# A change to a kernel

A Trainium2 kernel in raw Bass. Each change is traced through the code before it is run; then its result is given, and at the end why.

## The inputs

From the reference program:

~~~python
kernel_name = 'mk_adj_resnorm_d2_adj_r2_16d374'
_drawn_inputs = setup_inputs
def setup_inputs(seed: int=0):
    np.random.seed(seed)
    _w = jnp.asarray
    def _rec_inputs():
        import jax
        import jax.numpy as jnp
        _gk = jax.random.key(seed)
        x = -9.806e-05 + 1 * jax.random.normal(jax.random.fold_in(_gk, 1), (8192, 64), jnp.float32)
        _w = (1.0 + jnp.arange(8192, dtype=jnp.float32)) ** (-0.5)
        _w = _w / _w.mean()
        _pij = jnp.clip(0.000488281 * _w[:, None] * _w[None, :], 0.0, 1.0)
        _a = jax.random.uniform(jax.random.fold_in(_gk, 2), (8192, 8192)) < _pij
        adj = _a.astype(jnp.int32)
        return (x, adj)
    x, adj = _rec_inputs()
    def _L0_gnn_setup():
        import jax, jax.numpy as jnp
        import numpy as np
        ALPHA = 0.2
        MASK_VAL = -9000000000000000.0
        key = jax.random.key(seed)
        k1, k2, k3 = jax.random.split(key, 3)
        N, D = (4096, 64)
        h = jax.random.normal(k1, (N, D), dtype=jnp.float32)
        adj = jax.random.randint(k2, (N, N), 0, 2, dtype=jnp.int32)
        a = jax.random.normal(k3, (2 * D, 1), dtype=jnp.float32) * (1.414 / np.sqrt(D))
        return {'h': h, 'adj': adj, 'a': a}
    _L0_gnn_all = _L0_gnn_setup()
    _L0_gnn_in = {k: v for k, v in _L0_gnn_all.items() if k in ('a',)}
    del _L0_gnn_all
    def _L1_gnn_setup():
        import jax, jax.numpy as jnp
        import numpy as np
        N = 4096
        F_IN = 64
        F_OUT = 64
        NEG_SLOPE = 0.01
        MASK_FILL = -1000000000000.0
        key = jax.random.key(seed)
        k1, k2, k3, k4 = jax.random.split(key, 4)
        x = jax.random.normal(k1, (N, F_IN), dtype=jnp.float32)
        adj_matrix = jax.random.randint(k2, (N, N), 0, 2, dtype=jnp.int32)
        W = jax.random.normal(k3, (F_IN, F_OUT), dtype=jnp.float32) * (1.0 / np.sqrt(F_IN))
        a = jax.random.normal(k4, (2 * F_IN, 1), dtype=jnp.float32) * (1.0 / np.sqrt(2 * F_IN))
        return {'x': x, 'adj_matrix': adj_matrix, 'W': W, 'a': a}
    _L1_gnn_all = _L1_gnn_setup()
    _L1_gnn_in = {k: v for k, v in _L1_gnn_all.items() if k in ('W', 'a')}
    del _L1_gnn_all
    return {'x': x, 'adj': adj, 'L0_gnn_a': _L0_gnn_in['a'], 'L1_gnn_W': _L1_gnn_in['W'], 'L1_gnn_a': _L1_gnn_in['a']}
def setup_inputs(seed=0):
    import zlib
    import numpy as np
    out = dict(_drawn_inputs(seed))
    spreads = {}
    factors = {}
    for name, (base, spread) in spreads.items():
        noise = np.random.default_rng([zlib.crc32(name.encode()), seed]).standard_normal(out[name].shape)
        drawn = base * np.exp(spread * noise) if base else spread * noise
        out[name] = jnp.asarray(drawn.astype(out[name].dtype))
    for name, factor in factors.items():
        out[name] = (out[name] * factor).astype(out[name].dtype)
    return out
~~~

## The kernel

This version passes the check below.

~~~python
import numpy as np
import concourse.bass as bass
from concourse import mybir
from contextlib import ExitStack
FP32 = mybir.dt.float32
BF16 = mybir.dt.bfloat16
FP16 = mybir.dt.float16
INT16 = mybir.dt.int16
UINT16 = mybir.dt.uint16
INT32 = mybir.dt.int32
ALU = mybir.AluOpType
ACT = mybir.ActivationFunctionType
AX = mybir.AxisListType
P = 128
N = 8192
F = 64
FE = F + 1
BLOCKS = N // P
GROUPS = 8
GB = BLOCKS // GROUPS
GN = GB * P
JB = 4
BATCHES = BLOCKS // JB
UNROLL = 4
QUADS = BATCHES // UNROLL
CONSTS = 8 * 16
PARTS_PER_QUAD = GROUPS // QUADS
PARTS = 3
HALF = GB // 2
BANK = 512
HUGE = 2.0 ** 100
PLUS_BITS = 0x3C00
EPS = 1e-5
SLOPES = (0.2, 0.01)
ADJ_SLOTS, S1_SLOTS, S2_SLOTS = 4, 2, 4
SLOTS = (S1_SLOTS, S2_SLOTS)
LB = GROUPS * BATCHES
LAYER_FREES = 2 + 2 * GROUPS
SUM_AFTER = 0
ROOT_AFTER_XT = 5
ELU_AFTER, ROOT_AFTER = 6, 10
FREE = 1
FINISH_STEPS = (16, 17)
def build(nc, x_rows, x_cols, adj_t, a0_row, a0, a1, w, w_t, out):
    ctx = ExitStack()
    def sb(name, shape, dt=FP32):
        return ctx.enter_context(nc.sbuf_tensor(name, shape, dt))
    def sem(name):
        return ctx.enter_context(nc.semaphore(name))
    with ctx:
        x_sb = sb("x_sb", [P, BLOCKS, F])
        h_sb = sb("h_sb", [P, BLOCKS, FE])
        hs_sb = sb("hs_sb", [P, BLOCKS, 2, PARTS, FE], BF16)
        u_row = sb("u_row", [P, N])
        adj_sb = sb("adj_sb", [P, ADJ_SLOTS, JB, GN], BF16)
        sign_sb = sb("sign_sb", [P, S2_SLOTS, JB, GN], FP16)
        s1_sb = sb("s1_sb", [P, S1_SLOTS, JB, GN], BF16)
        s2_sb = sign_sb[:, :, :, :].bitcast(BF16)
        stage = sb("stage", [P, GB, 2, FE])
        stage_2 = sb("stage_2", [P, GB, 2, FE])
        num = stage_2[:, :, 0, :]
        tmp = stage_2[:, :, 1, :]
        xt_sb = s1_sb[:, :, :, :].rearrange("p k j i -> p (k j i)").bitcast(FP32)\
            .rearrange("p (c n) -> p c n", c=GROUPS)
        product = sign_sb[:, 2:4, :, :].rearrange("p k j i -> p (k j i)").bitcast(FP32)\
            .rearrange("p (b f) -> p b f", b=BLOCKS)
        hsum_group = sign_sb[:, 1, :, :].rearrange("p j i -> p (j i)").bitcast(FP32)[:, 0:GROUPS * FE]\
            .rearrange("p (c f) -> p c f", c=GROUPS)
        ident = sb("ident", [P, P])
        ones = sb("ones", [P, P])
        a_row = sb("a_row", [P, 2, F])
        a0_sb = sb("a0_sb", [P, 2])
        w_ext = sb("w_ext", [P, F + 2])
        a_wide = [sb("a0_wide", [P, P]), sb("a1_wide", [P, P])]
        a1_sb = sb("a1_sb", [F, 2])
        w_t_sb = sb("w_t_sb", [F, 2, F])
        uv = sb("uv", [P, BLOCKS, 2])
        v_huge = sb("v_huge", [P, BLOCKS])
        fac = sb("fac", [P, 4, BLOCKS])
        peak = sb("peak", [P, BLOCKS])
        vmax_part = sb("vmax_part", [P, 1])
        vmax_one = sb("vmax_one", [1, 1])
        vmax = sb("vmax", [P, 1])
        hsum_part = sb("hsum_part", [P, FE])
        hsum = sb("hsum", [P, FE])
        small = sb("small", [P, 6, GB])
        acc = ctx.enter_context(nc.psum_tensor("acc", [P, GB, BANK], FP32))
        consts_loaded = sem("consts_loaded")
        x_loaded = sem("x_loaded")
        xt_loaded = sem("xt_loaded")
        ident_made = sem("ident_made")
        adj_loaded = [sem(f"adj_loaded{i}") for i in range(ADJ_SLOTS)]
        w_projected = sem("w_projected")
        w_ready = sem("w_ready")
        xt_made = sem("xt_made")
        xt_copied = sem("xt_copied")
        u_made = sem("u_made")
        h_made = sem("h_made")
        v_ready = sem("v_ready")
        u_copied = sem("u_copied")
        h_copied = sem("h_copied")
        stat_in = sem("stat_in")
        stat_out = sem("stat_out")
        exp_in = sem("exp_in")
        exp_out = sem("exp_out")
        vector_step = sem("vector_step")
        parts_ready = sem("parts_ready")
        stage_filled = sem("stage_filled")
        part_made = sem("part_made")
        sign_ready = sem("sign_ready")
        adj_read = sem("adj_read")
        masks_ready = sem("masks_ready")
        masks_used = sem("masks_used")
        half_summed = sem("half_summed")
        first_copied = sem("first_copied")
        acc_free = sem("acc_free")
        mid_added = sem("mid_added")
        stage_read = sem("stage_read")
        elu_in = sem("elu_in")
        elu_out = sem("elu_out")
        norm_in = sem("norm_in")
        norm_ln = sem("norm_ln")
        norm_out = sem("norm_out")
        rows_ready = sem("rows_ready")
        out_sent = sem("out_sent")
        block = ctx.enter_context(nc.Block())
        def of_group(g):
            return bass.ds(g * GB, GB)
        sums = acc[:, :, 0:2 * PARTS * FE].rearrange("p b (s t f) -> p b s t f", s=2, t=PARTS)
        def u_banks(layer, c):
            first = 2 * (c % 4) if layer == 0 else 2 + 2 * (c % 2)
            return acc[:, first:first + 2, :]
        h_banks = acc[:, 6:8, :].rearrange("p r (m c) -> p r m c", m=HALF)
        @block.gpsimd
        def _(pool):
            pool.memset(ident[:, :], 0.0).then_inc(ident_made, 1)
            pool.wait_ge(ident_made, 1)
            pool.affine_select(out=ident[:, :], in_=ident[:, :], compare_op=ALU.not_equal, fill=1.0,
                               base=0, pattern=[[-1, P]], channel_multiplier=1).then_inc(ident_made, 1)
            def load(batch, k):
                pool.dma_start(adj_sb[:, k, :, :].rearrange("p j i -> p (j i)"),
                               adj_t[bass.ds(batch * P, P), :]).then_inc(adj_loaded[k], 16)
            pool.wait_ge(x_loaded, 16)
            pool.wait_ge(xt_loaded, 16)
            for layer in range(2):
                if layer == 0:
                    for k in range(ADJ_SLOTS):
                        load(k, k)
                with pool.Fori(1 - layer, LB // UNROLL) as q:
                    for k in range(UNROLL):
                        pool.wait_ge(adj_read, layer * LB + q * UNROLL + k + 1 - ADJ_SLOTS)
                        load(q * UNROLL + k, k)
        @block.sync
        def _(sp):
            for half in range(2):
                rows = slice(half * F, (half + 1) * F)
                sp.dma_start(a0_sb[rows, :], a0).then_inc(consts_loaded, 16)
                sp.dma_start(w_ext[rows, 0:F], w).then_inc(consts_loaded, 16)
                sp.dma_start(w_t_sb[:, half, :], w_t).then_inc(consts_loaded, 16)
            sp.dma_start(a1_sb[:, :], a1).then_inc(consts_loaded, 16)
            sp.dma_start(a_row[:, :, :].rearrange("p k f -> p (k f)"), a0_row.to_broadcast([P, 2 * F]))\
                .then_inc(consts_loaded, 16)
            sp.dma_start(x_sb[:, :, :], x_rows).then_inc(x_loaded, 16)
            with sp.Fori(0, GROUPS) as g:
                sp.wait_ge(rows_ready, FREE + GROUPS + g + 1)
                sp.dma_start(out[:, of_group(g), :], x_sb[:, of_group(g), :]).then_inc(out_sent, 16)
            sp.wait_ge(out_sent, 16 * GROUPS)
        @block.tensor
        def _(pe):
            pe.sem_inc(masks_used, S2_SLOTS)
            pe.wait_ge(consts_loaded, CONSTS)
            nc.tensor.matmul(acc[:, 7, 0:2], w_t_sb[:, :, :].rearrange("k r m -> k (r m)"), a1_sb[:, :],
                             start=True, stop=True).then_inc(w_projected, 1)
            pe.wait_ge(w_ready, 1)
            pe.wait_ge(ident_made, 2)
            def project_u(layer, c):
                for half in range(2):
                    rows = slice(half * F, (half + 1) * F)
                    ins = nc.tensor.matmul(u_banks(layer, c)[:, half, :], a_wide[layer][rows, :],
                                           xt_sb[rows, c, :], start=True, stop=True)
                ins.then_inc(u_made, 1)
            def transpose(c):
                pe.wait_ge(rows_ready, FREE + c + 1)
                for m in range(HALF):
                    ins = nc.tensor.transpose(
                        acc[:, c % 2, m * P:(m + 1) * P],
                        x_sb[:, c * GB + 2 * m:c * GB + 2 * m + 2, :].rearrange("p b f -> p (b f)"), ident[:, :])
                ins.then_inc(xt_made, 1)
            def project_h(c):
                for m in range(HALF):
                    for half in range(2):
                        rows = slice(half * F, (half + 1) * F)
                        ins = nc.tensor.matmul(h_banks[:, half, m, 0:F + 2], xt_sb[rows, c, m * P:(m + 1) * P],
                                               w_ext[rows, :], start=True, stop=True)
                ins.then_inc(h_made, 1)
            def prepare(layer):
                if layer == 0:
                    pe.wait_ge(xt_loaded, 16)
                    for c in range(GROUPS):
                        if c >= 4:
                            pe.wait_ge(u_copied, c - 3)
                        project_u(layer, c)
                else:
                    pe.wait_ge(acc_free, LAYER_FREES)
                    transpose(0)
                    transpose(1)
                    for c in range(GROUPS):
                        pe.wait_ge(xt_copied, c + 1)
                        if c >= 2:
                            pe.wait_ge(u_copied, GROUPS + c - 1)
                        project_u(layer, c)
                        if c >= 1:
                            pe.wait_ge(h_copied, 1 + c)
                        project_h(c)
                        if c + 2 < GROUPS:
                            transpose(c + 2)
                pe.wait_ge(stat_in, 2 * layer + 1)
                nc.tensor.transpose(acc[0:1, 0, 0:P], vmax_part[:, :], ident[:, :])
                nc.tensor.matmul(acc[:, 1, 0:FE], ones[:, :], hsum_part[:, :], start=True, stop=True)\
                    .then_inc(stat_out, 1)
                pe.wait_ge(stat_in, 2 * layer + 2)
                nc.tensor.matmul(acc[:, 0, P:P + 1], ones[0:1, :], vmax_one[:, :], start=True, stop=True)\
                    .then_inc(stat_out, 1)
            def quad(layer, g, q, first=False, last=False):
                for k in range(UNROLL):
                    batch = q * UNROLL + k
                    if k % 2 == 0:
                        pe.wait_ge(parts_ready, FREE + layer * GROUPS + PARTS_PER_QUAD * q + k // 2 + 1)
                    pe.wait_ge(masks_ready, layer * LB + g * BATCHES + batch + 1)
                    for b in range(GB):
                        if first and k == 0 and b % HALF == 0:
                            pe.wait_ge(acc_free, layer * LAYER_FREES + 2 * g + 1 + b // HALF)
                        for j in range(JB):
                            for s, mask in enumerate((s1_sb, s2_sb)):
                                ins = nc.tensor.matmul(
                                    acc[:, b, s * PARTS * FE:(s + 1) * PARTS * FE],
                                    mask[:, k % SLOTS[s], j, b * P:(b + 1) * P],
                                    hs_sb[:, bass.ds(batch * JB + j, 1), s, :, :].rearrange(
                                        "p o t f -> p (o t f)"),
                                    start=first and k == 0 and j == 0 and s == 0,
                                    stop=last and k == UNROLL - 1 and j == JB - 1 and s == 1,
                                    skip_group_check=True)
                        if last and k == UNROLL - 1 and b == HALF - 1:
                            ins.then_inc(half_summed, 1)
                    ins.then_inc(masks_used, 1)
            for layer in range(2):
                prepare(layer)
                with pe.Fori(0, GROUPS) as g:
                    quad(layer, g, 0, first=True)
                    with pe.Fori(1, QUADS - 1) as q:
                        quad(layer, g, q)
                    quad(layer, g, QUADS - 1, last=True)
        @block.scalar
        def _(act):
            def sign(layer, g, batch):
                k = batch % S2_SLOTS
                act.wait_ge(masks_used, layer * LB + g * BATCHES + batch + 1)
                first_target = (g + batch) * GN - batch * GN
                for j in range(JB):
                    ins = nc.scalar.activation(sign_sb[:, k, j, :], u_row[:, bass.ds(first_target, GN)], ACT.Sign,
                                               bias=v_huge[:, bass.ds(batch * JB + j, 1)])
                ins.then_inc(sign_ready, 1)
            def round_parts(layer, pair, part):
                for k, buffer in enumerate((stage, stage_2)):
                    act.wait_ge(stage_filled, 2 * PARTS * (layer * GROUPS // 2 + pair) + 2 * part + k + 1)
                    nc.scalar.copy(hs_sb[:, of_group(2 * pair + k), :, part, :], buffer[:, :, :, :])\
                        .then_inc(part_made if part < PARTS - 1 else parts_ready, 1)
            def copy_first(layer, g):
                done = layer * GROUPS + g
                act.wait_ge(stage_read, FREE + done)
                for half in range(2):
                    if half == 0:
                        act.wait_ge(half_summed, done + 1)
                    else:
                        act.wait_ge(masks_used, S2_SLOTS + layer * LB + (g + 1) * BATCHES)
                    banks = slice(half * HALF, (half + 1) * HALF)
                    nc.scalar.copy(stage[:, banks, :, :], sums[:, banks, :, 0, :]).then_inc(first_copied, 1)
            def elu_exp(g):
                act.wait_ge(elu_in, g + 1)
                nc.scalar.activation(num[:, :, 0:F], num[:, :, 0:F], ACT.Exp).then_inc(elu_out, 1)
            def norm_root(layer, g):
                done = layer * GROUPS + g
                act.wait_ge(norm_in, done + 1)
                nc.scalar.activation(small[:, 3, :], small[:, 2, :], ACT.Ln).then_inc(norm_ln, 1)
                act.wait_ge(norm_ln, done + 1)
                nc.scalar.activation(small[:, 3, :], small[:, 3, :], ACT.Exp, scale=-0.5).then_inc(norm_out, 1)
            for layer in range(2):
                if layer == 0:
                    act.dma_start(xt_sb, x_cols).then_inc(xt_loaded, 16)
                    act.wait_ge(x_loaded, 16)
                    nc.scalar.copy(h_sb[:, :, 0:F], x_sb[:, :, :]).then_inc(h_copied, 1)
                else:
                    for c in range(GROUPS):
                        act.wait_ge(xt_made, c + 1)
                        nc.scalar.copy(xt_sb[:, c, :], acc[:, c % 2, :]).then_inc(xt_copied, 1)
                        if c == ROOT_AFTER_XT:
                            norm_root(0, GROUPS - 1)
                act.wait_ge(u_copied, (layer + 1) * GROUPS)
                act.wait_ge(v_ready, layer + 1)
                sign(layer, 0, 0)
                act.wait_ge(exp_in, layer + 1)
                nc.scalar.activation(fac[:, :, :], fac[:, :, :], ACT.Exp).then_inc(exp_out, 1)
                for part in range(PARTS):
                    round_parts(layer, 0, part)
                for batch in range(BATCHES):
                    q, k = divmod(batch, UNROLL)
                    if batch > 0:
                        sign(layer, 0, batch)
                    if q < QUADS - 1 and k > 0:
                        round_parts(layer, q + 1, k - 1)
                with act.Fori(1, GROUPS) as g:
                    for batch in range(BATCHES):
                        sign(layer, g, batch)
                        if batch == SUM_AFTER + 1:
                            copy_first(layer, g - 1)
                        if batch == ELU_AFTER and layer == 1:
                            elu_exp(g - 1)
                        if batch == ROOT_AFTER:
                            norm_root(layer, g - 1)
                copy_first(layer, GROUPS - 1)
                if layer == 1:
                    elu_exp(GROUPS - 1)
                    norm_root(layer, GROUPS - 1)
        @block.vector
        def _(dve):
            count = [0]
            def link(ins, base=None):
                count[0] += 1
                ins.then_inc(vector_step, 1)
                dve.wait_ge(vector_step, count[0] if base is None else base + count[0])
            def wide(ap, n, dim=2):
                shape = [P, GB, n]
                return ap.unsqueeze(dim).to_broadcast(shape)
            tt, ts, stt = nc.vector.tensor_tensor, nc.vector.tensor_scalar, nc.vector.scalar_tensor_tensor
            for free in (stage_read, parts_ready, rows_ready):
                dve.sem_inc(free, FREE)
            nc.vector.memset(h_sb[:, :, F:FE], 1.0)
            nc.vector.memset(ones[:, :], 1.0)
            dve.wait_ge(consts_loaded, CONSTS)
            ts(a_wide[0][:, :], a0_sb[:, 0:1].to_broadcast([P, P]), HUGE, None, ALU.mult)
            dve.wait_ge(w_projected, 1)
            link(nc.vector.tensor_copy(w_ext[:, F:F + 2], acc[:, 7, 0:2]))
            ts(a_wide[1][:, :], w_ext[:, F:F + 1].to_broadcast([P, P]), HUGE, None, ALU.mult).then_inc(w_ready, 1)
            def keep_u(layer, c):
                dve.wait_ge(u_made, layer * GROUPS + c + 1)
                ts(u_row[:, c * GN:(c + 1) * GN].bitcast(INT32).rearrange("p (m r n) -> p r m n", m=HALF, r=2),
                   u_banks(layer, c).bitcast(INT32).rearrange("p r (m n) -> p r m n", m=HALF), -2, None,
                   ALU.bitwise_and).then_inc(u_copied, 1)
            def keep_h(c):
                blocks = of_group(c)
                dve.wait_ge(h_made, c + 1)
                nc.vector.tensor_copy(uv[:, blocks, :].rearrange("p (m r) c -> p r m c", r=2),
                                      h_banks[:, :, :, F:F + 2])
                nc.vector.tensor_copy(h_sb[:, blocks, 0:F].rearrange("p (m r) c -> p r m c", r=2),
                                      h_banks[:, :, :, 0:F]).then_inc(h_copied, 1)
            def sum_h(c):
                nc.vector.reduce_sum(hsum_group[:, c, :], h_sb[:, of_group(c), :].rearrange("p b f -> p f b"), AX.X)
            def multiply_a(k):
                link(tt(product, x_sb[:, :, :], a_row[:, k, :].unsqueeze(1).to_broadcast([P, BLOCKS, F]), ALU.mult))
            def prepare(layer):
                if layer == 0:
                    dve.wait_ge(x_loaded, 16)
                    multiply_a(0)
                    link(nc.vector.reduce_sum(uv[:, :, 0], product, AX.X))
                    keep_u(0, 0)
                    multiply_a(1)
                    keep_u(0, 1)
                    link(nc.vector.reduce_sum(uv[:, :, 1], product, AX.X))
                    keep_u(0, 2)
                    dve.wait_ge(h_copied, 1)
                    for c in range(GROUPS):
                        sum_h(c)
                        if c + 3 < GROUPS:
                            keep_u(0, c + 3)
                else:
                    finish = {0: scale, 1: mean_if_alone, 2: divide, 3: centre, 4: variance, 5: normalise}
                    for c in range(GROUPS):
                        if c in finish:
                            finish[c](0, GROUPS - 1, 0)
                        keep_u(1, c)
                        keep_h(c)
                        dve.wait_ge(h_copied, 1 + c + 1)
                        sum_h(c)
                link(ts(v_huge[:, :], uv[:, :, 1], HUGE, 2.0 ** -30, ALU.mult, ALU.add))
                v_bits = v_huge[:, :].bitcast(INT32)
                ts(v_bits, v_bits, 1, None, ALU.bitwise_or).then_inc(v_ready, 1)
                nc.vector.reduce_max(vmax_part[:, :], uv[:, :, 1], AX.X)
                nc.vector.reduce_sum(hsum_part[:, :], hsum_group[:, :, :].rearrange("p c f -> p f c"), AX.X)\
                    .then_inc(stat_in, 1)
                dve.wait_ge(stat_out, 2 * layer + 1)
                nc.vector.tensor_copy(hsum[:, :], acc[:, 1, 0:FE])
                nc.vector.reduce_max(vmax_one[:, :], acc[0:1, 0, 0:P], AX.X).then_inc(stat_in, 1)
                dve.wait_ge(stat_out, 2 * layer + 2)
                nc.vector.tensor_copy(vmax[:, :], acc[:, 0, P:P + 1]).then_inc(acc_free, 2)
                dve.wait_ge(acc_free, layer * LAYER_FREES + 2)
                ts(fac[:, 0, :], uv[:, :, 0], vmax[:, :], None, ALU.add)
                ts(fac[:, 1, :], uv[:, :, 0], vmax[:, :], SLOPES[layer], ALU.add, ALU.mult)
                ts(fac[:, 2, :], uv[:, :, 1], vmax[:, :], None, ALU.subtract)
                link(ts(fac[:, 3, :], uv[:, :, 1], vmax[:, :], SLOPES[layer], ALU.subtract, ALU.mult))
                link(tt(peak[:, :], fac[:, 0, :], fac[:, 1, :], ALU.max))
                tt(fac[:, 0, :], fac[:, 0, :], peak[:, :], ALU.subtract)
                tt(fac[:, 1, :], fac[:, 1, :], peak[:, :], ALU.subtract).then_inc(exp_in, 1)
                dve.wait_ge(exp_out, layer + 1)
            def multiply(layer, pair):
                for k, buffer in enumerate((stage, stage_2)):
                    blocks = of_group(2 * pair + k)
                    dve.wait_ge(parts_ready, FREE + layer * GROUPS + max(2 * pair + k - 1, 0))
                    tt(buffer[:, :, 0, :], h_sb[:, blocks, :], wide(fac[:, 2, blocks], FE), ALU.mult)
                    tt(buffer[:, :, 1, :], h_sb[:, blocks, :], wide(fac[:, 3, blocks], FE), ALU.mult)\
                        .then_inc(stage_filled, 1)
            def take_away(layer, pair, part):
                for k, buffer in enumerate((stage, stage_2)):
                    rounded = hs_sb[:, of_group(2 * pair + k), :, part, :]
                    dve.wait_ge(part_made, 2 * (PARTS - 1) * (layer * GROUPS // 2 + pair) + 2 * part + k + 1)
                    tt(buffer[:, :, :, :], buffer[:, :, :, :], rounded, ALU.subtract).then_inc(stage_filled, 1)
            def classify(layer, g, batch):
                t, k = layer * LB + g * BATCHES + batch, batch % ADJ_SLOTS
                adj = adj_sb[:, k, :, :].bitcast(INT16)
                kind = sign_sb[:, k, :, :].bitcast(INT16)
                dve.wait_ge(adj_loaded[k], 16 * (layer * LB // UNROLL + g * QUADS + batch // UNROLL + 1))
                dve.wait_ge(sign_ready, t + 1)
                tt(kind, adj, sign_sb[:, k, :, :].bitcast(UINT16), ALU.min).then_inc(adj_read, 1)
            def compare(layer, g, batch):
                t, k = layer * LB + g * BATCHES + batch, batch % S2_SLOTS
                kind = sign_sb[:, k, :, :].bitcast(INT16)
                dve.wait_ge(adj_read, t + 1)
                dve.wait_ge(masks_used, t + 1 + S2_SLOTS - S1_SLOTS)
                ts(s1_sb[:, batch % S1_SLOTS, :, :], kind, float(PLUS_BITS), None, ALU.is_equal)
                ts(s2_sb[:, k, :, :], kind, float(PLUS_BITS), None, ALU.is_gt).then_inc(masks_ready, 1)
            def add_parts(layer, g):
                for half in range(2):
                    banks = slice(half * HALF, (half + 1) * HALF)
                    dve.wait_ge(first_copied, 2 * (layer * GROUPS + g) + half + 1)
                    step = layer * GROUPS * 2 + 2 * g + half
                    tt(stage[:, banks, :, :], stage[:, banks, :, :], sums[:, banks, :, 1, :], ALU.add)\
                        .then_inc(mid_added, 1)
                    dve.wait_ge(mid_added, step + 1)
                    tt(stage[:, banks, :, :], stage[:, banks, :, :], sums[:, banks, :, 2, :], ALU.add)\
                        .then_inc(acc_free, 1)
            y, o = num[:, :, 0:F], tmp[:, :, 0:F]
            def scale(layer, g, base):
                rows = of_group(g)
                dve.wait_ge(acc_free, layer * LAYER_FREES + 2 + 2 * (g + 1))
                dve.wait_ge(rows_ready, FREE + layer * GROUPS + g)
                tt(num, stage[:, :, 0, :], wide(fac[:, 0, rows], FE), ALU.mult)
                link(tt(tmp, stage[:, :, 1, :], wide(fac[:, 1, rows], FE), ALU.mult), base)
                tt(num, num, tmp, ALU.add).then_inc(stage_read, 1)
            def mean_if_alone(layer, g, base):
                dve.wait_ge(stage_read, FREE + layer * GROUPS + g + 1)
                link(ts(small[:, 0, :], num[:, :, F], 0.0, None, ALU.is_equal), base)
                link(tt(tmp, wide(hsum[:, :], FE, 1), wide(small[:, 0, :], FE), ALU.mult), base)
                link(tt(num, num, tmp, ALU.add), base)
            def divide(layer, g, base):
                link(nc.vector.reciprocal(small[:, 1, :], num[:, :, F]), base)
                link(tt(o, num[:, :, 0:F], wide(small[:, 1, :], F), ALU.mult), base)
                if layer == 0:
                    link(stt(y, o, 0.0, x_sb[:, of_group(g), :], ALU.max, ALU.add), base)
                else:
                    ts(y, o, 0.0, None, ALU.min).then_inc(elu_in, 1)
            def elu(layer, g, base):
                if layer == 1:
                    dve.wait_ge(elu_out, g + 1)
                    link(stt(y, o, 0.0, y, ALU.max, ALU.add), base)
                    link(stt(y, y, -1.0, x_sb[:, of_group(g), :], ALU.add, ALU.add), base)
            def centre(layer, g, base):
                link(nc.vector.reduce_sum(small[:, 0, :], y, AX.X), base)
                link(ts(small[:, 1, :], small[:, 0, :], 1.0 / F, None, ALU.mult), base)
                link(tt(y, y, wide(small[:, 1, :], F), ALU.subtract), base)
            def variance(layer, g, base):
                link(tt(o, y, y, ALU.mult), base)
                link(nc.vector.reduce_sum(small[:, 0, :], o, AX.X), base)
                ts(small[:, 2, :], small[:, 0, :], 1.0 / F, EPS, ALU.mult, ALU.add).then_inc(norm_in, 1)
            def normalise(layer, g, base):
                root, t = small[:, 3, :], small[:, 4, :]
                dve.wait_ge(norm_out, layer * GROUPS + g + 1)
                link(tt(t, root, root, ALU.mult), base)
                link(tt(t, t, small[:, 2, :], ALU.mult), base)
                link(ts(t, t, -0.5, 1.5, ALU.mult, ALU.add), base)
                link(tt(small[:, 5, :], root, t, ALU.mult), base)
                tt(x_sb[:, of_group(g), :], num[:, :, 0:F], wide(small[:, 5, :], F), ALU.mult)\
                    .then_inc(rows_ready, 1)
            for layer in range(2):
                if layer == 1:
                    dve.wait_ge(masks_used, S2_SLOTS + LB)
                    dve.wait_ge(sign_ready, LB)
                prepare(layer)
                multiply(layer, 0)
                classify(layer, 0, 0)
                take_away(layer, 0, 0)
                compare(layer, 0, 0)
                take_away(layer, 0, 1)
                for batch in range(BATCHES):
                    q, k = divmod(batch, UNROLL)
                    if batch > 0:
                        classify(layer, 0, batch)
                        compare(layer, 0, batch)
                    if q < QUADS - 1 and k == 0:
                        multiply(layer, q + 1)
                    elif q < QUADS - 1 and k < PARTS:
                        take_away(layer, q + 1, k - 1)
                pieces = {1: scale, 2: mean_if_alone, 4: divide, 7: elu, 8: centre, 9: variance, 12: normalise}
                start, steps = count[0], FINISH_STEPS[layer]
                with dve.Fori(1, GROUPS) as g:
                    base = (g - 1) * steps
                    for batch in range(BATCHES):
                        classify(layer, g, batch)
                        if batch == SUM_AFTER + 1:
                            add_parts(layer, g - 1)
                        compare(layer, g, batch)
                        if batch in pieces:
                            pieces[batch](layer, g - 1, base)
                assert count[0] - start == steps
                count[0] = start + (GROUPS - 1) * steps
                add_parts(layer, GROUPS - 1)
                if layer == 1:
                    for piece in pieces.values():
                        piece(layer, GROUPS - 1, 0)
    return nc
def kernel(x, adj, L0_gnn_a, L1_gnn_W, L1_gnn_a):
    import concourse.bacc as bacc
    from concourse.bass_utils import run_bass_kernel_spmd
    x, adj, a0, w, a1 = (np.asarray(v) for v in (x, adj, L0_gnn_a, L1_gnn_W, L1_gnn_a))
    adj_t = adj.reshape(GROUPS, GN, BATCHES, JB, P).transpose(0, 2, 4, 3, 1)
    arrays = {
        "x_rows": x.reshape(BLOCKS, P, F).transpose(1, 0, 2),
        "x_cols": x.reshape(GROUPS, HALF, 2, P, F).transpose(2, 4, 0, 1, 3).reshape(2 * F, GROUPS, HALF * P),
        "adj_t": adj_t.reshape(GROUPS * BATCHES * P, JB * GN),
        "a0_row": a0.T,
        "a0": a0.reshape(2, F).T,
        "a1": a1.reshape(2, F).T,
        "w": w,
        "w_t": w.T,
    }
    arrays = {name: np.ascontiguousarray(v) for name, v in arrays.items()}
    nc = bacc.Bacc("TRN2", target_bir_lowering=False, num_devices=1)
    args = [nc.dram_tensor(name, v.shape, mybir.dt.from_np(v.dtype), kind="ExternalInput").ap()
            for name, v in arrays.items()]
    out = nc.dram_tensor("out", (P, BLOCKS, F), FP32, kind="ExternalOutput").ap()
    build(nc, *args, out)
    result = run_bass_kernel_spmd(nc, [arrays], core_ids=[0]).results[0]["out"]
    return result.transpose(1, 0, 2).reshape(N, F)
~~~

## The check

Each version is built for the chip and then run in the instruction-level simulator with its race detector on. The run must end, and the outputs must be finite and agree with the reference within bounds. A version can fail by a data race, a semaphore race, a deadlock, NaN or inf, wrong values, a read of memory that it has not written, or a refusal by the build. The simulator fills memory that was never written with NaN and refuses most reads of bytes that still belong to an earlier tile.

## Change 1, to the kernel above

~~~diff
--- before.py
+++ after.py
@@ -37,6 +37,7 @@
 LB = GROUPS * BATCHES
 LAYER_FREES = 2 + 2 * GROUPS
 SUM_AFTER = 0
+EARLY = 4
 ROOT_AFTER_XT = 5
 ELU_AFTER, ROOT_AFTER = 6, 10
 FREE = 1
@@ -50,7 +51,8 @@
     with ctx:
         x_sb = sb("x_sb", [P, BLOCKS, F])
         h_sb = sb("h_sb", [P, BLOCKS, FE])
-        hs_sb = sb("hs_sb", [P, BLOCKS, 2, PARTS, FE], BF16)
+        hs_flat = sb("hs_flat", [P, BLOCKS * 2 * PARTS * FE], BF16)
+        hs_sb = hs_flat[:, :].rearrange("p (b s t f) -> p b s t f", b=BLOCKS, s=2, t=PARTS)
         u_row = sb("u_row", [P, N])
         adj_sb = sb("adj_sb", [P, ADJ_SLOTS, JB, GN], BF16)
         sign_sb = sb("sign_sb", [P, S2_SLOTS, JB, GN], FP16)
@@ -60,12 +62,10 @@
         stage_2 = sb("stage_2", [P, GB, 2, FE])
         num = stage_2[:, :, 0, :]
         tmp = stage_2[:, :, 1, :]
-        xt_sb = s1_sb[:, :, :, :].rearrange("p k j i -> p (k j i)").bitcast(FP32)\
-            .rearrange("p (c n) -> p c n", c=GROUPS)
-        product = sign_sb[:, 2:4, :, :].rearrange("p k j i -> p (k j i)").bitcast(FP32)\
-            .rearrange("p (b f) -> p b f", b=BLOCKS)
-        hsum_group = sign_sb[:, 1, :, :].rearrange("p j i -> p (j i)").bitcast(FP32)[:, 0:GROUPS * FE]\
-            .rearrange("p (c f) -> p c f", c=GROUPS)
+        words = hs_flat[:, :].bitcast(FP32)
+        xt_sb = words[:, 0:N // 2].rearrange("p (c n) -> p c n", c=GROUPS)
+        product = words[:, N // 2:N].rearrange("p (b f) -> p b f", b=BLOCKS)
+        hsum_group = words[:, N:N + GROUPS * FE].rearrange("p (c f) -> p c f", c=GROUPS)
         ident = sb("ident", [P, P])
         ones = sb("ones", [P, P])
         a_row = sb("a_row", [P, 2, F])
@@ -97,6 +97,7 @@
         u_made = sem("u_made")
         h_made = sem("h_made")
         v_ready = sem("v_ready")
+        u_cleared = sem("u_cleared")
         u_copied = sem("u_copied")
         h_copied = sem("h_copied")
         stat_in = sem("stat_in")
@@ -214,6 +215,7 @@
                         project_h(c)
                         if c + 2 < GROUPS:
                             transpose(c + 2)
+                pe.wait_ge(u_copied, (layer + 1) * GROUPS)
                 pe.wait_ge(stat_in, 2 * layer + 1)
                 nc.tensor.transpose(acc[0:1, 0, 0:P], vmax_part[:, :], ident[:, :])
                 nc.tensor.matmul(acc[:, 1, 0:FE], ones[:, :], hsum_part[:, :], start=True, stop=True)\
@@ -252,14 +254,21 @@
                     quad(layer, g, QUADS - 1, last=True)
         @block.scalar
         def _(act):
+            def sign_block(layer, g, batch, j):
+                ins = nc.scalar.activation(
+                    sign_sb[:, batch % S2_SLOTS, j, :],
+                    u_row[:, bass.ds((g + batch) * GN - batch * GN, GN)], ACT.Sign,
+                    bias=v_huge[:, batch * JB + j:batch * JB + j + 1])
+                if j == JB - 1:
+                    ins.then_inc(sign_ready, 1)
             def sign(layer, g, batch):
-                k = batch % S2_SLOTS
                 act.wait_ge(masks_used, layer * LB + g * BATCHES + batch + 1)
-                first_target = (g + batch) * GN - batch * GN
                 for j in range(JB):
-                    ins = nc.scalar.activation(sign_sb[:, k, j, :], u_row[:, bass.ds(first_target, GN)], ACT.Sign,
-                                               bias=v_huge[:, bass.ds(batch * JB + j, 1)])
-                ins.then_inc(sign_ready, 1)
+                    sign_block(layer, g, batch, j)
+            def keep_u(layer, c):
+                act.wait_ge(u_made, layer * GROUPS + c + 1)
+                nc.scalar.copy(u_row[:, c * GN:(c + 1) * GN].rearrange("p (m r n) -> p r m n", m=HALF, r=2),
+                               u_banks(layer, c).rearrange("p r (m n) -> p r m n", m=HALF)).then_inc(u_copied, 1)
             def round_parts(layer, pair, part):
                 for k, buffer in enumerate((stage, stage_2)):
                     act.wait_ge(stage_filled, 2 * PARTS * (layer * GROUPS // 2 + pair) + 2 * part + k + 1)
@@ -290,24 +299,42 @@
                     act.wait_ge(x_loaded, 16)
                     nc.scalar.copy(h_sb[:, :, 0:F], x_sb[:, :, :]).then_inc(h_copied, 1)
                 else:
-                    for c in range(GROUPS):
-                        act.wait_ge(xt_made, c + 1)
-                        nc.scalar.copy(xt_sb[:, c, :], acc[:, c % 2, :]).then_inc(xt_copied, 1)
+                    early = [(batch, j) for batch in range(EARLY) for j in range(JB)]
+                    act.wait_ge(sign_ready, LB)
+                    for c in range(GROUPS + 1):
+                        if c < GROUPS:
+                            act.wait_ge(xt_made, c + 1)
+                            nc.scalar.copy(xt_sb[:, c, :], acc[:, c % 2, :]).then_inc(xt_copied, 1)
+                        if c >= 1:
+                            keep_u(1, c - 1)
                         if c == ROOT_AFTER_XT:
                             norm_root(0, GROUPS - 1)
-                act.wait_ge(u_copied, (layer + 1) * GROUPS)
-                act.wait_ge(v_ready, layer + 1)
-                sign(layer, 0, 0)
+                        if c == 3:
+                            act.wait_ge(v_ready, 3)
+                            act.wait_ge(u_cleared, 3)
+                            act.wait_ge(masks_used, LB + S2_SLOTS)
+                        if c >= 3:
+                            for batch, j in early[:3]:
+                                sign_block(1, 0, batch, j)
+                            early = early[3:]
+                if layer == 0:
+                    for c in range(GROUPS):
+                        keep_u(0, c)
+                        if c == 3:
+                            act.wait_ge(v_ready, 2)
+                            act.wait_ge(u_cleared, 1)
+                            sign(0, 0, 0)
                 act.wait_ge(exp_in, layer + 1)
                 nc.scalar.activation(fac[:, :, :], fac[:, :, :], ACT.Exp).then_inc(exp_out, 1)
                 for part in range(PARTS):
                     round_parts(layer, 0, part)
                 for batch in range(BATCHES):
                     q, k = divmod(batch, UNROLL)
-                    if batch > 0:
+                    if batch >= (1 if layer == 0 else EARLY):
                         sign(layer, 0, batch)
                     if q < QUADS - 1 and k > 0:
                         round_parts(layer, q + 1, k - 1)
+                act.wait_ge(u_cleared, 2 * layer + 2)
                 with act.Fori(1, GROUPS) as g:
                     for batch in range(BATCHES):
                         sign(layer, g, batch)
@@ -341,11 +368,14 @@
             dve.wait_ge(w_projected, 1)
             link(nc.vector.tensor_copy(w_ext[:, F:F + 2], acc[:, 7, 0:2]))
             ts(a_wide[1][:, :], w_ext[:, F:F + 1].to_broadcast([P, P]), HUGE, None, ALU.mult).then_inc(w_ready, 1)
-            def keep_u(layer, c):
-                dve.wait_ge(u_made, layer * GROUPS + c + 1)
-                ts(u_row[:, c * GN:(c + 1) * GN].bitcast(INT32).rearrange("p (m r n) -> p r m n", m=HALF, r=2),
-                   u_banks(layer, c).bitcast(INT32).rearrange("p r (m n) -> p r m n", m=HALF), -2, None,
-                   ALU.bitwise_and).then_inc(u_copied, 1)
+            def clear_u(layer, first, last):
+                dve.wait_ge(u_copied, layer * GROUPS + last)
+                bits = u_row[:, first * GN:last * GN].bitcast(INT32)
+                ts(bits, bits, -2, None, ALU.bitwise_and).then_inc(u_cleared, 1)
+            def lift_v(blocks):
+                link(ts(v_huge[:, blocks], uv[:, blocks, 1], HUGE, 2.0 ** -30, ALU.mult, ALU.add))
+                v_bits = v_huge[:, blocks].bitcast(INT32)
+                ts(v_bits, v_bits, 1, None, ALU.bitwise_or).then_inc(v_ready, 1)
             def keep_h(c):
                 blocks = of_group(c)
                 dve.wait_ge(h_made, c + 1)
@@ -354,39 +384,42 @@
                 nc.vector.tensor_copy(h_sb[:, blocks, 0:F].rearrange("p (m r) c -> p r m c", r=2),
                                       h_banks[:, :, :, 0:F]).then_inc(h_copied, 1)
             def sum_h(c):
-                nc.vector.reduce_sum(hsum_group[:, c, :], h_sb[:, of_group(c), :].rearrange("p b f -> p f b"), AX.X)
+                link(nc.vector.reduce_sum(hsum_group[:, c, :],
+                                          h_sb[:, of_group(c), :].rearrange("p b f -> p f b"), AX.X))
             def multiply_a(k):
                 link(tt(product, x_sb[:, :, :], a_row[:, k, :].unsqueeze(1).to_broadcast([P, BLOCKS, F]), ALU.mult))
             def prepare(layer):
                 if layer == 0:
                     dve.wait_ge(x_loaded, 16)
-                    multiply_a(0)
-                    link(nc.vector.reduce_sum(uv[:, :, 0], product, AX.X))
-                    keep_u(0, 0)
-                    multiply_a(1)
-                    keep_u(0, 1)
-                    link(nc.vector.reduce_sum(uv[:, :, 1], product, AX.X))
-                    keep_u(0, 2)
+                    for k in (1, 0):
+                        multiply_a(k)
+                        link(nc.vector.reduce_sum(uv[:, :, k], product, AX.X))
+                        if k == 1:
+                            lift_v(slice(0, 2 * GB))
+                            lift_v(slice(2 * GB, BLOCKS))
+                            clear_u(0, 0, 1)
                     dve.wait_ge(h_copied, 1)
                     for c in range(GROUPS):
                         sum_h(c)
-                        if c + 3 < GROUPS:
-                            keep_u(0, c + 3)
                 else:
                     finish = {0: scale, 1: mean_if_alone, 2: divide, 3: centre, 4: variance, 5: normalise}
                     for c in range(GROUPS):
                         if c in finish:
                             finish[c](0, GROUPS - 1, 0)
-                        keep_u(1, c)
                         keep_h(c)
                         dve.wait_ge(h_copied, 1 + c + 1)
                         sum_h(c)
-                link(ts(v_huge[:, :], uv[:, :, 1], HUGE, 2.0 ** -30, ALU.mult, ALU.add))
-                v_bits = v_huge[:, :].bitcast(INT32)
-                ts(v_bits, v_bits, 1, None, ALU.bitwise_or).then_inc(v_ready, 1)
+                        if c == 1:
+                            lift_v(slice(0, 2 * GB))
+                            clear_u(1, 0, 1)
+                        if c == 6:
+                            classify(1, 0, 0)
+                    lift_v(slice(2 * GB, BLOCKS))
                 nc.vector.reduce_max(vmax_part[:, :], uv[:, :, 1], AX.X)
                 nc.vector.reduce_sum(hsum_part[:, :], hsum_group[:, :, :].rearrange("p c f -> p f c"), AX.X)\
                     .then_inc(stat_in, 1)
+                if layer == 0:
+                    classify(0, 0, 0)
                 dve.wait_ge(stat_out, 2 * layer + 1)
                 nc.vector.tensor_copy(hsum[:, :], acc[:, 1, 0:FE])
                 nc.vector.reduce_max(vmax_one[:, :], acc[0:1, 0, 0:P], AX.X).then_inc(stat_in, 1)
@@ -485,9 +518,8 @@
                     dve.wait_ge(sign_ready, LB)
                 prepare(layer)
                 multiply(layer, 0)
-                classify(layer, 0, 0)
+                compare(layer, 0, 0)
                 take_away(layer, 0, 0)
-                compare(layer, 0, 0)
                 take_away(layer, 0, 1)
                 for batch in range(BATCHES):
                     q, k = divmod(batch, UNROLL)
@@ -498,6 +530,8 @@
                         multiply(layer, q + 1)
                     elif q < QUADS - 1 and k < PARTS:
                         take_away(layer, q + 1, k - 1)
+                    if batch == BATCHES - 3:
+                        clear_u(layer, 1, GROUPS)
                 pieces = {1: scale, 2: mean_if_alone, 4: divide, 7: elu, 8: centre, 9: variance, 12: normalise}
                 start, steps = count[0], FINISH_STEPS[layer]
                 with dve.Fori(1, GROUPS) as g:
~~~

### Trace

1. Hunks in order.
 - `EARLY = 4`: a constant.
 - `hs_sb` becomes a view of `hs_flat`. `xt_sb`, `product` and `hsum_group` leave `s1_sb`/`sign_sb` for FP32 words of `hs_flat`.
 - New semaphore `u_cleared`.
 - PE: a wait on `u_copied` before the statistics.
 - ACT: `sign_block`; `keep_u` (PSUM to `u_row`) moves here; layer 1 interleaves 16 early sign blocks; layer 0 signs batch 0 after `keep_u(0, 3)`; a `u_cleared` wait stands before the Fori.
 - DVE: `clear_u`, `lift_v`, a linked `sum_h`, `classify(…,0,0)` moved into `prepare`, `compare` moved ahead of `take_away`, `clear_u(layer, 1, GROUPS)` at batch 13.

2. Size and shape. `hs_flat` has 64·2·3·65 = 24960 bf16, which is 12480 words, the same bytes as before. `xt_sb` takes words 0..4095, `product` 4096..8191 and `hsum_group` 8192..8711. All fit, and the three are disjoint. The sub-views reshape to 8×512, 64×64 and 8×65. One group of `hs_sb` is 1560 words.

3. Layer 0 aliasing. Does `round_parts(0, 0, 0)` overwrite `xt_sb` before PE has read it? It writes words 0..3119. ACT first ran `keep_u(0, 0..7)`, whose last wait is `u_made` >= 8, on the last projection. `product` and `hsum_group` are last read by DVE before it increments `stat_in`. The ACT writes over those words wait on `stage_filled`, which comes from later DVE instructions. The xt DMA ended before PE projected. Closed.

4. Layer 1 aliasing. ACT writes `xt_sb[:, c, :]` after `xt_made` c+1. PE computes the transposes after all layer 0 matmuls, and the Trainium skill (the TensorE page) says matmuls complete in program order, so the `hs_sb` reads are over. DVE writes `hsum_group` after `dve.wait_ge(masks_used, S2_SLOTS + LB)`. Could `round_parts(1, …)` overwrite `xt_sb` under `project_h(7)`? It waits on `stage_filled`, incremented after DVE passed `h_made` >= 8 in `keep_h(7)`. Closed.

5. `u_cleared` and `v_ready` counts. `clear_u(0,0,1)` gives 1, `clear_u(0,1,8)` 2, `clear_u(1,0,1)` 3, `clear_u(1,1,8)` 4. ACT waits for 1, then 2·0+2 = 2, then 3, then 4. `lift_v` gives 2 in layer 0, then 3 after c == 1, then 4. ACT waits for 2 and 3. Early batches 0..3 read `v_huge` blocks 0..15, exactly `slice(0, 2 * GB)`. Batch 4 reads block 16, from the fourth lift, and no wait names 4. ACT does wait for `exp_in` >= 2, incremented by a DVE instruction after that lift, with linked waits between. Closed.

6. `u_row` ordering.
 - ACT `keep_u(1, 0)` overwrites bytes that ACT signs read in layer 0 g=0. `act.wait_ge(sign_ready, LB)` needs 128, and layer 0 makes 8·16 = 128.
 - DVE cleared groups 1..7 in layer 0 before `u_cleared` 2, on which ACT waited before its Fori.
 - `clear_u(layer, 1, GROUPS)` waits for `u_copied` 8 or 16 and touches groups 1..7, while the g=0 signs read group 0 only.
 - Group 0 is cleared before its first sign, through the waits for 1 and 3.

   Clearing the low bit after a plain FP32 copy gives the same bits as clearing on the way out of PSUM. The values are near 2^100, finite.

7. PSUM banks. In layer 0, `u_banks` uses banks 2·(c%4). `project_u(0, 4)` waits for `u_copied` >= 1, an ACT increment now. The statistics write banks 0 and 1, from which ACT may still be reading groups 4 or 7's neighbours. `pe.wait_ge(u_copied, (layer + 1) * GROUPS)` requires all eight copies. In layer 1, c uses banks 2..3 or 4..5, and c=2 waits for `u_copied` >= 9, which is `keep_u(1, 0)`. The transposes use banks 0 and 1 behind `xt_copied`; `h_banks` are 6 and 7 behind `h_copied`. No two engines share a bank unordered.

8. Does layer 0 deadlock? ACT: `keep_u` 0..3, then waits for `v_ready` 2 and `u_cleared` 1. DVE does k=1 first, lifts twice, then `clear_u(0, 0, 1)` needs `u_copied` 1, already reachable. ACT's `sign(0,0,0)` needs `masks_used` 1, and it starts at 4. ACT then copies 4..7 and PE passes. DVE `classify(0,0,0)` needs `sign_ready` 1 and `adj_loaded[0]` 16. Pool loads that after `x_loaded` and `xt_loaded`. No cycle.

9. Layer 1, first trips. ACT c=0 copies xt 0. PE projects u and h for 0, then `transpose(2)`. ACT c=1 copies xt 1 and then `keep_u(1, 0)` gives 9. PE c=1 needs `h_copied` 2, from DVE `keep_h(0)`. DVE c=1 does `keep_h(1)`, lifts, and `clear_u(1,0,1)` waits for 9. At c=3 ACT copies xt 3 and `keep_u(1, 2)` gives 11; it then waits for `v_ready` 3, `u_cleared` 3 and `masks_used` 132, none of which needs a later ACT step.

10. Middle and last trips. ACT c=5 waits in `norm_root(0, 7)` for `norm_in` 8, from DVE `variance` at c=4. That needs `h_made` 4 only. DVE `normalise` at c=5 then fills `rows_ready` to 9, which `transpose(7)` at the end of PE's c=5 needs. DVE at c=6 runs `classify(1,0,0)` and needs `sign_ready` 129. ACT issues three blocks per trip from c=3, so batch 0's fourth block is issued at c=4, well before. Trips 3..8 offer 18 places for 16 blocks, so all are issued. `adj_loaded[0]` 16·33 depends on layer 0 reads alone. No cycle.

11. Slots of `sign_sb`. Early batches write slots 0..3 after `masks_used` 132, so PE has finished every old mask. Batch 4 waits for `LB + 5` = 133, which is PE's use of layer 1 batch 0. The main loop skips batches below 4 in layer 1 and below 1 in layer 0, so `sign_ready` stays one per batch. `compare(1,0,0)` waits for 128+1+2 = 131, met at 132; in layer 0 it waits for 3 against 4. The batch loop's `batch > 0` still skips batch 0, so `adj_read` and `masks_ready` count once.

12. DVE hazards on its own queue. The Trainium skill (the VectorE page) warns that DRAIN does not make a same-engine read after write safe.
 - `lift_v` links its first step before the OR.
 - `sum_h` is now linked, so the final `reduce_sum` has its inputs.
 - `uv` from `keep_h` is covered by the `h_copied` wait before `lift_v`.
 - `multiply_a` and its reduction are linked.
 - `v_huge` in layer 1 is rewritten after `dve.wait_ge(sign_ready, LB)`.

   The extra links lie outside the Fori, so `FINISH_STEPS` still holds.

13. Legality. The ACT `keep_u` reads PSUM in 4-byte elements as [P, 2, 4, 128] and writes a matching SBUF pattern: three free dimensions, as in `copy_first`. In `clear_u` both operands are SBUF INT32 with one free dimension. `hs_sb[:, bass.ds(...), s, :, :]` is a dynamic slice of a view, the form `out[:, of_group(g), :]` also takes; only builder behaviour bears on it.

14. Weighing. No fault was found. The riskiest new accesses are the xt copies and `round_parts` over shared `hs_flat` words, closed by PE order plus `xt_made` and by `h_made` through `stage_filled`; next the early signs, closed by `u_cleared` 3, `v_ready` 3 and `masks_used` 132. The forecast is that the version passes.

Verdict before the run: it passes the check (chance of passing: 88 in 100).

### Result

The version passed the check.

## Why change 1 passed

A near version failed with a data race:

~~~text
PsumBankConflict: PSUM bank conflict (core 0): PE WRITE(acc) and the earlier Activation READ(acc) both use PSUM bank 0, partitions 0-31, and nothing orders them: the earlier instruction is Activation instruction #11 and engine PE is only synchronized with Activation instructions through #6.
Prior Instruction I-2565 : ACT TensorCopy wait:S[u_made]>=5 out=[dt.float32@u_row_set+4096:[[8192, 128], [128, 2], [256, 4], [1, 128]]] in=[dt.float32@acc_set:[[4096, 128], [1, 1024]]]  update:S[u_copied]++1
[cut]
~~~

From that version to this one:

~~~diff
--- before.py
+++ after.py
@@ -216,4 +216,5 @@
                         if c + 2 < GROUPS:
                             transpose(c + 2)
+                pe.wait_ge(u_copied, (layer + 1) * GROUPS)
                 pe.wait_ge(stat_in, 2 * layer + 1)
                 nc.tensor.transpose(acc[0:1, 0, 0:P], vmax_part[:, :], ident[:, :])
~~~

In layer 0 `u_banks` puts group 4 in banks 2·(4 % 4) = 0 and 1. The statistics then write `acc[0:1, 0, 0:P]` in bank 0 and `acc[:, 1, 0:FE]` in bank 1. Before the change DVE copied `u_row` out of PSUM and later incremented `stat_in`, so that wait covered the copies. Now ACT copies, and `stat_in` comes from DVE, whose chain does not include the copy of group 4. In the loop PE waits at most for `u_copied` 4, which covers groups 0 to 3. `pe.wait_ge(u_copied, (layer + 1) * GROUPS)` demands all eight copies in layer 0.

The near version differs by that line only. Its message names a PE write against ACT's read with `wait:S[u_made]>=5`, output `u_row_set+4096` = 4·1024, group 4, in bank 0, with PE synchronized only through ACT instruction #6 and not #11. The PE instruction is likely the statistics transpose; its id is not printed.

The deciding rule is in the message and in the Trainium skill (the PSUM page): two engines must not use one bank and quadrant unordered. The page says silicon raises an error and colliding reads mostly get wrong data; no chip run is shown.

The trace in hindsight. The forecast was right. Step 7 decided it by naming the added PE wait. Two phrases are false. Step 7: "groups 4 or 7's neighbours"; in layer 0 only groups 0 and 4 use banks 0 and 1, group 7 uses 6 and 7 and group 6 uses 4 and 5, so group 4 alone is exposed. Step 10: "That needs `h_made` 4 only"; DVE must also pass `clear_u(1, 0, 1)`, which needs `u_copied` 9, reached by ACT's c=1 trip, so no cycle follows. Step 13 left the dynamic slice of a view to builder behaviour; the pass settles that the build takes it. The pass also agrees with the counts for `v_ready`, `u_cleared` and the early signs in the simulator.

To carry over. When PSUM copies move from one engine to another, check each later write to those banks: a wait on the old engine's later semaphore no longer covers the copies unless that engine's chain includes them; where it does not, the writer must be ordered after the last copy that used the bank, for example by a wait on the new engine's count up to that copy.
